# A change to a kernel

A Trainium2 kernel in raw Bass. Each change is traced through the code before it is run; then its result is given, and at the end why.

## The inputs

From the reference program:

~~~python
kernel_name = 'mk_conv_seq_d1_conv_nchw512_abba49'
_drawn_inputs = setup_inputs
def setup_inputs(seed: int = 0):
    np.random.seed(seed)
    _w = jnp.asarray
    def _rec_inputs():
        import jax
        import jax.numpy as jnp
        _gk = jax.random.key(seed)
        x = 7.22e-05 + 1 * jax.random.normal(jax.random.fold_in(_gk, 1), (16, 512, 32, 32), jnp.float32)
        return x
    x = _rec_inputs()
    def _L0_conv_setup():
        import jax, jax.numpy as jnp
        import numpy as np
        import math
        B, C, H, W = (16, 512, 32, 32)
        GROUPS = 32
        EPS = 1e-05
        def group_norm(x, w, b):
            Bx, Cx, Hx, Wx = x.shape
            xg = x.reshape(Bx, GROUPS, Cx // GROUPS, Hx, Wx)
            mean = xg.mean(axis=(2, 3, 4), keepdims=True)
            var = xg.var(axis=(2, 3, 4), keepdims=True)
            xg = (xg - mean) * jax.lax.rsqrt(var + EPS)
            xn = xg.reshape(Bx, Cx, Hx, Wx)
            return xn * w[None, :, None, None] + b[None, :, None, None]
        key = jax.random.key(seed)
        ks = jax.random.split(key, 4)
        x = jax.random.normal(ks[0], (B, C, H, W), dtype=jnp.float32)
        gn_w = jnp.ones((C,), dtype=jnp.float32)
        gn_b = jnp.zeros((C,), dtype=jnp.float32)
        qkv_w = jax.random.normal(ks[1], (3 * C, C), dtype=jnp.float32) * (1.0 / math.sqrt(C))
        qkv_b = jnp.zeros((3 * C,), dtype=jnp.float32)
        out_w = jax.random.normal(ks[2], (C, C), dtype=jnp.float32) * (1.0 / math.sqrt(C))
        out_b = jnp.zeros((C,), dtype=jnp.float32)
        return {'x': x, 'gn_w': gn_w, 'gn_b': gn_b, 'qkv_w': qkv_w, 'qkv_b': qkv_b, 'out_w': out_w, 'out_b': out_b}
    _L0_conv_all = _L0_conv_setup()
    _L0_conv_in = {k: v for k, v in _L0_conv_all.items() if k in ('gn_w', 'gn_b', 'qkv_w', 'qkv_b', 'out_w', 'out_b', )}
    del _L0_conv_all
    return {
        "x": x,
        "L0_conv_gn_w": _L0_conv_in["gn_w"],
        "L0_conv_gn_b": _L0_conv_in["gn_b"],
        "L0_conv_qkv_w": _L0_conv_in["qkv_w"],
        "L0_conv_qkv_b": _L0_conv_in["qkv_b"],
        "L0_conv_out_w": _L0_conv_in["out_w"],
        "L0_conv_out_b": _L0_conv_in["out_b"],
    }
def setup_inputs(seed=0):
    import zlib
    import numpy as np
    out = dict(_drawn_inputs(seed))
    spreads = {'L0_conv_gn_w': (1.0, 0.6),
     'L0_conv_gn_b': (0.0, 0.1),
     'L0_conv_qkv_b': (0.0, 0.1),
     'L0_conv_out_b': (0.0, 0.1)}
    factors = {}
    for name, (base, spread) in spreads.items():
        noise = np.random.default_rng([zlib.crc32(name.encode()), seed]).standard_normal(out[name].shape)
        drawn = base * np.exp(spread * noise) if base else spread * noise
        out[name] = jnp.asarray(drawn.astype(out[name].dtype))
    for name, factor in factors.items():
        out[name] = (out[name] * factor).astype(out[name].dtype)
    return out
~~~

## The kernel

This version passes the check below. Lines that stand in the diff are not repeated here, as marked.

~~~python
from contextlib import ExitStack
import numpy as np
import concourse.bass as bass
# ... lines 4 to 9 stand in the diff
P = 128
B, C, H, W = 16, 512, 32, 32
N = H * W
GROUPS = 32
EPS = 1e-5
SCALE = 1.0 / float(C) ** 0.5
CT = C // P
MT = N // P
HALF = 512
NB = N // HALF
RING = 3
UNITS = NB * CT + MT + NB * MT
DMA = 16
T0 = 0
S0 = T0 + NB * CT
V0 = S0 + MT
S1 = V0 + MT
SCORES = (S0, S1)
BQ, BK, BV, GW, GB, BO = (CT * i for i in range(6))
def attention_kernel(nc, x, wq, wk, wv, wo_t, cols, block_avg, out):
    x_v = x.rearrange("b (k p) n -> b p k n", p=P)
    out_v = out.rearrange("b (k p) n -> b p k n", p=P)
    w_v = [[w.rearrange("(k p) n -> p k n", p=P) for w in pair] for pair in ((wk, wq), (wv, wo_t))]
    ctx = ExitStack()
    with ctx:
        def sb(name, shape, dt=FP32):
            return ctx.enter_context(nc.sbuf_tensor(name, shape, dt))
        def ps(name, shape):
            return ctx.enter_context(nc.psum_tensor(name, shape, FP32))
        def sem(name):
            return ctx.enter_context(nc.semaphore(name))
        xs = sb("xs", [P, 2, CT, N])
        h_hi, h_lo = (sb(f"h_{s}", [P, CT, N], FP32R) for s in ("hi", "lo"))
        t_hi, t_lo = (sb(f"t_{s}", [P, CT, N], FP32R) for s in ("hi", "lo"))
        v_hi, v_lo = (sb(f"v_{s}", [P, MT, C], FP32R) for s in ("hi", "lo"))
        p_hi, p_lo = (sb(f"p_{s}", [P, MT, HALF], FP32R) for s in ("hi", "lo"))
        g_hi, g_lo = (sb(f"g_{s}", [P, CT, C], FP32R) for s in ("hi", "lo"))
        u_hi, u_lo = (sb(f"u_{s}", [P, CT, C], FP32R) for s in ("hi", "lo"))
        stage = sb("stage", [P, MT + 1, HALF])
        colpart = sb("colpart", [P, HALF])
        colall = sb("colall", [P, HALF])
        inv = sb("inv", [P, HALF])
# ... lines 52 to 59 stand in the diff
            sb(n, [P, CT]) for n in ("gmean", "dmean", "spread", "veps", "rstd", "h_scale", "shift", "h_bias",
                                     "minus_half"))
# ... lines 62 to 74 stand in the diff
        product_bank = ([ring[:, 2, :], ring[:, 0, :], ring[:, 1, :], av[:, 0, :]],
# ... lines 76 to 82 stand in the diff
        s_first = [sem(f"first_image_loaded{k}") for k in range(CT)]
        s_x = [sem(f"x_loaded{i}") for i in range(2)]
# ... lines 85 to 96 stand in the diff
        s_kbc = sem("keybias_copied")
        s_mean, s_var = sem("group_mean_done"), sem("group_var_done")
        s_pused = sem("p_tile_used")
        s_bank = sem("av_bank_done")
        s_thi, s_tlo = sem("t_hi_done"), sem("t_lo_done")
        s_vhi, s_vlo = sem("v_hi_done"), sem("v_lo_done")
        s_copied = sem("scores_copied")
        s_sub = sem("max_subtracted")
        s_exp = sem("exp_done")
        s_phi, s_plo = sem("p_hi_done"), sem("p_lo_done")
        s_maxh, s_maxp = sem("max_first_tiles"), sem("max_by_partition")
        s_sumh, s_sump = sem("sum_first_tiles"), sem("sum_by_partition")
        s_maxall, s_sumall = sem("max_all"), sem("sum_all")
        s_inv = sem("inverse_done")
        s_scaled, s_result = sem("output_scaled"), sem("result_done")
        s_stats, s_aggr = sem("stats_done"), sem("channel_stats_done")
        s_norm = sem("norm_step")
# ... lines 114 to 120 stand in the diff
            eng.wait_ge(sem, count)
            eng.sem_inc(s_carrier, 1)
        block = ctx.enter_context(nc.Block())
        @block.sync
        def _(sp):
            sp.dma_start(col[:, :], cols).then_inc(s_col, DMA)
            sp.dma_start(avg[:, :], block_avg).then_inc(s_col, DMA)
            for k in range(CT):
# ... lines 129 to 142 stand in the diff
                if load:
                    sp.wait_ge(s_stored[par], (b - par) * DMA + 2 * DMA)
                    sp.dma_start(xs[:, par, :, :], x_v[b + 2]).then_inc(s_x[par], DMA)
            with sp.Fori(0, B - 3, 2) as b:
# ... lines 147 to 155 stand in the diff
                nc.tensor.matmul(ps_out, st_hi, m_hi, start=first, stop=False)
                nc.tensor.matmul(ps_out, st_hi, m_lo, start=False, stop=False)
                return nc.tensor.matmul(ps_out, st_lo, m_hi, start=False, stop=last)
            def unit(j, stat, mov):
                for k in range(CT):
# ... lines 161 to 167 stand in the diff
                    cs = slice(i * P, (i + 1) * P)
                    a = three(product_bank[w][i], w_hi[w][:, 2 * k, cs], w_lo[w][:, 2 * k, cs],
# ... lines 170 to 183 stand in the diff
            def group_var(n):
                pe.wait_ge(s_norm, n * NORM + 4)
                nc.tensor.matmul(ps_var, avg[:, :], spread[:, :], start=True, stop=True).then_inc(s_var, 1)
            pe.wait_ge(s_col, 2 * DMA)
            group_mean(0)
            weight_product(0, 0)
            group_var(0)
# ... lines 191 to 204 stand in the diff
                for m in range(MT):
                    if m in during:
                        during[m]()
                    pe.wait_ge(s_plo, b * (2 * MT) + MT * nb + m + 1)
                    for c in range(CT):
                        if nb == 1 and m == 0:
                            pe.wait_ge(s_scaled, b * (2 * CT) + c + 1)
                        cs = slice(c * P, (c + 1) * P)
                        a = three(av[:, c, :], v_hi[:, m, cs], v_lo[:, m, cs], p_hi[:, m, :], p_lo[:, m, :],
                                  m == 0, m == MT - 1)
                        if m == MT - 1:
                            a.then_inc(s_bank, 1)
                    if nb == 0 and m < MT - 1:
                        a.then_inc(s_pused, 1)
            def image(b, more):
                pe.wait_ge(s_hlo, b * CT + CT)
                for j in range(NB * CT):
                    half, i = j // CT, j % CT
                    if j >= RING:
                        pe.wait_ge(s_tlo, b * 8 + j - RING + 1)
                    unit(T0 + j,
                         lambda k: (g_hi[:, k, i * P:(i + 1) * P], g_lo[:, k, i * P:(i + 1) * P]),
# ... lines 227 to 238 stand in the diff
                        j = SCORES[nb] + m
                        if nb == 0 and m in (0, CT):
                            pe.wait_ge(s_tlo, b * 8 + m + CT)
                        if nb == 0 and m < RING:
                            pe.wait_ge(s_tlo, b * 8 + 8 - RING + m + 1)
                        elif nb == 1 and m < RING:
                            pe.wait_ge(s_vlo, b * 8 + 8 - RING + m + 1)
                        else:
                            pe.wait_ge(s_copied, b * (2 * MT) + MT * nb + m - RING + 1)
                        unit(j,
                             lambda k: (t_hi[:, k, m * P:(m + 1) * P], t_lo[:, k, m * P:(m + 1) * P]),
                             lambda k: (h_hi[:, k, nb * HALF:(nb + 1) * HALF],
                                        h_lo[:, k, nb * HALF:(nb + 1) * HALF]))
                scores(0)
                pe.wait_ge(s_prod_lo, 2 * CT)
                for m in range(MT):
                    if m < RING:
                        pe.wait_ge(s_copied, b * (2 * MT) + MT - RING + m + 1)
                    else:
                        pe.wait_ge(s_vlo, b * 8 + m - RING + 1)
                    unit(V0 + m,
                         lambda k: (h_hi[:, k, m * P:(m + 1) * P], h_lo[:, k, m * P:(m + 1) * P]),
                         lambda k: (u_hi[:, k, :], u_lo[:, k, :]))
                scores(1)
                pe.wait_ge(s_vlo, b * 8 + 8)
                output_half(b, 0, {2: lambda: group_mean(b + 1), 4: lambda: group_var(b + 1)} if more else {})
                output_half(b, 1)
            with pe.Fori(0, B - 1) as b:
                image(b, True)
            image(B - 1, False)
        @block.scalar
        def _(act):
            def part_hi(out, ps_in, bias=0.0):
                return nc.scalar.activation(out, ps_in, ACT.Identity, bias=bias)
            def weight_part(w, k):
                act.wait_ge(s_w[w][k], 2 * DMA)
                nc.scalar.activation(w_hi[w][:, 2 * k:2 * k + 2, :], raw[:, k, :, :], ACT.Copy).then_inc(s_whi, 1)
            def product_part(w, i):
                act.wait_ge(s_prod, w * CT + i + 1)
                part_hi(product_hi[w][:, i, :], product_bank[w][i]).then_inc(s_prod_hi, 1)
            def normed(n, par, k, first=False):
                if k == 0:
                    act.wait_ge(s_norm, n * NORM + NORM)
                    if not first:
                        act.wait_ge(s_sumh, n * 2)
                        act.wait_ge(s_plo, n * (2 * MT) - MT // 2)
                elif k >= 2:
                    act.wait_ge(s_hlo, n * CT + k - 1)
                    act.wait_ge(s_hdot, n * CT + k - 1)
                for out, done in ((h_full[k % 2], s_hf), (h_hi[:, k, :], s_hhi)):
                    nc.scalar.activation(out, xs[:, par, k, :], ACT.Identity, bias=h_bias[:, k:k + 1],
                                         scale=h_scale[:, k:k + 1]).then_inc(done, 1)
            for k in range(CT):
                weight_part(0, k)
            normed(0, 0, 0, True)
            normed(0, 0, 1)
            weight_part(1, 0)
            weight_part(1, 1)
            product_part(0, 0)
            weight_part(1, 2)
            weight_part(1, 3)
            for i in range(1, CT):
                product_part(0, i)
            normed(0, 0, 2)
# ... lines 303 to 309 stand in the diff
                    act.wait_ge(s_unit, b * UNITS + SCORES[nb] + m + 1)
                    if nb == 1 and m in (0, MT // 2):
                        act.wait_ge(s_plo, b * (2 * MT) + m + MT // 2)
                        act.wait_ge(s_sumh if m == 0 else s_sump, b * 2 + 1)
                    nc.scalar.activation(stage[:, m, :], ring[:, (SCORES[nb] + m) % RING, :], ACT.Identity,
                                         bias=keybias[:, m:m + 1]).then_inc(s_copied, 1)
            def exponential(b, nb, m):
                act.wait_ge(s_sub, b * (2 * MT) + MT * nb + m + 1)
                nc.scalar.activation(stage[:, m, :], stage[:, m, :], ACT.Exp, scale=SCALE).then_inc(s_exp, 1)
            def p_part(b, nb, m):
                act.wait_ge(s_exp, b * (2 * MT) + MT * nb + m + 1)
                if nb == 1:
                    if m < MT - 1:
                        act.wait_ge(s_pused, b * (MT - 1) + m + 1)
                    else:
                        act.wait_ge(s_bank, b * (2 * CT) + CT)
                nc.scalar.activation(p_hi[:, m, :], stage[:, m, :], ACT.Copy).then_inc(s_phi, 1)
            def v_part(b, m):
                act.wait_ge(s_unit, b * UNITS + V0 + m + 1)
                part_hi(v_hi[:, m, :], ring[:, (V0 + m) % RING, :]).then_inc(s_vhi, 1)
            def image(b, par, more):
                for j in range(NB * CT):
                    half, i = j // CT, j % CT
# ... lines 333 to 343 stand in the diff
                    v_part(b, m)
                for m in range(MT):
                    exponential(b, 0, m)
                    if m + 2 < MT:
                        v_part(b, m + 2)
                    p_part(b, 0, m)
                copy_scores(b, 1)
                exponential(b, 1, 0)
                for m in range(MT):
                    if m + 1 < MT:
                        exponential(b, 1, m + 1)
                    p_part(b, 1, m)
                if more:
                    for k in range(CT):
                        normed(b + 1, 1 - par, k)
            with act.Fori(0, B - 3, 2) as b:
                image(b, 0, True)
                image(b + 1, 1, True)
            image(B - 2, 0, True)
            image(B - 1, 1, False)
        @block.gpsimd
        def _(pool):
            nc.gpsimd.memset(minus_half[:, :], -0.5).then_inc(s_half, 1)
            pool.wait_ge(s_half, 1)
            pool.wait_ge(s_bb, 2)
            nc.gpsimd.partition_all_reduce(bqk[:, :], bb_sum[:, :], P, bass.bass_isa.ReduceOp.add).then_inc(s_bqk, 1)
            def inverse_deviation(n):
                pool.wait_ge(s_norm, n * NORM + 5)
                nc.gpsimd.tensor_tensor(rstd[:, :], veps[:, :], minus_half[:, :], ALU.pow).then_inc(s_rstd, 1)
            def h_part(n, k):
                pool.wait_ge(s_hf, n * CT + k + 1)
                pool.wait_ge(s_hhi, n * CT + k + 1)
                nc.gpsimd.tensor_tensor(h_lo[:, k, :], h_full[k % 2], h_hi[:, k, :].bitcast(FP32),
                                        ALU.subtract).then_inc(s_hlo, 1)
            def over_partitions(b, nb, op, ready, done):
# ... lines 379 to 386 stand in the diff
                over_partitions(b, 1, bass.bass_isa.ReduceOp.max, s_maxp, s_maxall)
                if more:
                    inverse_deviation(b + 1)
                    for k in range(CT):
                        h_part(b + 1, k)
                over_partitions(b, 1, bass.bass_isa.ReduceOp.add, s_sump, s_sumall)
            with pool.Fori(0, B - 1) as b:
                image(b, True)
# ... lines 395 to 414 stand in the diff
                                        product_hi[w][:, i, :].bitcast(FP32), ALU.subtract).then_inc(s_prod_lo, 1)
            def channel_stats(n, par, loaded=None):
                if loaded is not None:
                    dve.wait_ge(s_x[par], loaded)
                for k in range(CT):
                    if loaded is None:
                        dve.wait_ge(s_first[k], DMA)
                    for s in range(NB):
                        nc.vector.bn_stats(stats[:, k, s, :],
                                           xs[:, par, k, s * HALF:(s + 1) * HALF]).then_inc(s_stats, 1)
                lone_wait(dve, s_stats, (n + 1) * (CT * NB))
                for k in range(CT):
                    nc.vector.bn_aggr(mv[:, k, :], stats[:, k, :, :].rearrange("p s e -> p (s e)")).then_inc(s_aggr, 1)
            def about_mean(n):
                at = n * NORM
                dve.wait_ge(s_mean, n + 1)
                nc.vector.tensor_copy(gmean[:, :], ps_mean).then_inc(s_norm, 1)
                nc.vector.tensor_tensor(dmean[:, :], ps_mean, mv[:, :, 0], ALU.subtract).then_inc(s_norm, 1)
                dve.wait_ge(s_norm, at + 2)
                nc.vector.tensor_tensor(shift[:, :], dmean[:, :], dmean[:, :], ALU.mult).then_inc(s_norm, 1)
                dve.wait_ge(s_norm, at + 3)
                nc.vector.tensor_tensor(spread[:, :], shift[:, :], mv[:, :, 1], ALU.add).then_inc(s_norm, 1)
            def variance(n):
                dve.wait_ge(s_var, n + 1)
                nc.vector.tensor_scalar(veps[:, :], ps_var, EPS, None, ALU.add).then_inc(s_norm, 1)
            def affine(n):
                at = n * NORM
                dve.wait_ge(s_rstd, n + 1)
                nc.vector.tensor_tensor(h_scale[:, :], rstd[:, :], col[:, GW:GW + CT], ALU.mult).then_inc(s_norm, 1)
                dve.wait_ge(s_norm, at + 6)
                nc.vector.tensor_tensor(shift[:, :], h_scale[:, :], gmean[:, :], ALU.mult).then_inc(s_norm, 1)
                dve.wait_ge(s_norm, at + 7)
                nc.vector.tensor_tensor(h_bias[:, :], col[:, GB:GB + CT], shift[:, :], ALU.subtract).then_inc(s_norm, 1)
            def dot_step(n, k):
                dve.wait_ge(s_hf, n * CT + k + 1)
                if k == 0:
                    nc.vector.tensor_scalar(h_dot, h_full[0], k_dir[:, 0:1], None, ALU.mult).then_inc(s_hdot, 1)
                else:
                    dve.wait_ge(s_hdot, n * CT + k)
# ... lines 454 to 489 stand in the diff
                    nc.vector.tensor_reduce(stage[:, MT, :], stage[:, 0:MT // 2, :].rearrange("p s n -> p n s"),
                                            AX.X, op).then_inc(half_done, 1)
                else:
                    dve.wait_ge(ready, b * (2 * MT) + MT * (nb + 1))
                    dve.wait_ge(half_done, b * 2 + nb + 1)
                    nc.vector.tensor_reduce(colpart[:, :], stage[:, MT // 2:MT + 1, :].rearrange("p s n -> p n s"),
                                            AX.X, op).then_inc(done, 1)
            def key_max(b, nb, first):
                over_tiles(b, nb, first, ALU.max, s_copied, s_maxh, s_maxp)
            def key_sum(b, nb, first):
                over_tiles(b, nb, first, ALU.add, s_exp, s_sumh, s_sump)
            def subtract_max(b, nb, m):
                if m == 0:
                    dve.wait_ge(s_maxall, b * 2 + nb + 1)
                nc.vector.tensor_tensor(stage[:, m, :], stage[:, m, :], colall[:, :], ALU.subtract).then_inc(s_sub, 1)
            def p_rest(b, nb, m):
                dve.wait_ge(s_phi, b * (2 * MT) + MT * nb + m + 1)
                nc.vector.tensor_tensor(p_lo[:, m, :], stage[:, m, :], p_hi[:, m, :].bitcast(FP32),
                                        ALU.subtract).then_inc(s_plo, 1)
            def v_rest(b, m):
                dve.wait_ge(s_vhi, b * 8 + m + 1)
                nc.vector.tensor_tensor(v_lo[:, m, :], ring[:, (V0 + m) % RING, :], v_hi[:, m, :].bitcast(FP32),
                                        ALU.subtract).then_inc(s_vlo, 1)
            def inverse(b, nb):
                dve.wait_ge(s_sumall, b * 2 + nb + 1)
                nc.vector.reciprocal(inv[:, :], colall[:, :]).then_inc(s_inv, 1)
            def scale_output(b, nb, c):
                dve.wait_ge(s_inv, b * 2 + nb + 1)
                dve.wait_ge(s_bank, b * (2 * CT) + CT * nb + c + 1)
                if c == 3:
                    dve.wait_ge(s_result, b * (2 * CT) + CT * nb + 1)
                nc.vector.tensor_tensor(scaled_at[c % 3], av[:, c, :], inv[:, :], ALU.mult).then_inc(s_scaled, 1)
            def add_input(b, par, nb, c):
                dve.wait_ge(s_scaled, b * (2 * CT) + CT * nb + c + 1)
# ... lines 524 to 536 stand in the diff
                    here = slice(half * HALF, (half + 1) * HALF)
                    dve.wait_ge(s_thi, b * 8 + j + 1)
                    nc.vector.scalar_tensor_tensor(t_lo[:, i, here], ring[:, (T0 + j) % RING, :], t_bias[:, i:i + 1],
                                                   t_hi[:, i, here].bitcast(FP32), ALU.add,
# ... lines 541 to 546 stand in the diff
                    v_rest(b, m)
                for m in range(MT):
                    subtract_max(b, 0, m)
                    if m >= 1:
                        p_rest(b, 0, m - 1)
                    if m + 2 < MT:
                        v_rest(b, m + 2)
                    if m == MT // 2 + 1:
                        key_sum(b, 0, True)
                p_rest(b, 0, MT - 1)
                key_sum(b, 0, False)
                dve.wait_ge(s_sump, b * 2 + 1)
                key_max(b, 1, True)
                inverse(b, 0)
                if more:
                    channel_stats(b + 1, 1 - par, (b - par) * (DMA // 2) + DMA)
                key_max(b, 1, False)
                if more:
                    about_mean(b + 1)
                subtract_max(b, 1, 0)
                subtract_max(b, 1, 1)
# ... lines 568 to 582 stand in the diff
                    dve.wait_ge(s_sump, b * 2 + 2)
# ... lines 584 to 590 stand in the diff
            image(B - 2, 0, True)
            image(B - 1, 1, False)
def kernel(x, L0_conv_gn_w, L0_conv_gn_b, L0_conv_qkv_w, L0_conv_qkv_b, L0_conv_out_w, L0_conv_out_b):
    import concourse.bacc as bacc
    from concourse.bass_utils import run_bass_kernel_spmd
    rows = np.concatenate([np.asarray(a).reshape(-1, P) for a in
                           (L0_conv_qkv_b, L0_conv_gn_w, L0_conv_gn_b, L0_conv_out_b)])
    arrays = {
        "x_in": np.ascontiguousarray(x).reshape(B, C, N),
        "wq": np.ascontiguousarray(L0_conv_qkv_w[0:C]),
        "wk": np.ascontiguousarray(L0_conv_qkv_w[C:2 * C]),
        "wv": np.ascontiguousarray(L0_conv_qkv_w[2 * C:3 * C]),
        "wo_t": np.ascontiguousarray(np.asarray(L0_conv_out_w).T),
        "cols": np.ascontiguousarray(rows.T),
        "block_avg": np.kron(np.eye(P * GROUPS // C), np.full((C // GROUPS,) * 2, GROUPS / C)).astype(np.float32),
    }
    nc = bacc.Bacc("TRN2", target_bir_lowering=False, num_devices=1, dynamic_dma_scratch_size=1024)
    ins = [nc.dram_tensor(n, a.shape, mybir.dt.from_np(a.dtype), kind="ExternalInput").ap() for n, a in arrays.items()]
    out = nc.dram_tensor("out", (B, C, N), FP32, kind="ExternalOutput").ap()
    attention_kernel(nc, *ins, out)
    r = run_bass_kernel_spmd(nc, [arrays], core_ids=[0])
    return r.results[0]["out"].reshape(B, C, H, W)
~~~

## The check

Each version is built for the chip and then run in the instruction-level simulator with its race detector on. The run must end, and the outputs must be finite and agree with the reference within bounds. A version can fail by a data race, a semaphore race, a deadlock, NaN or inf, wrong values, a read of memory that it has not written, or a refusal by the build. The simulator fills memory that was never written with NaN and refuses most reads of bytes that still belong to an earlier tile.

## Change 1, to the kernel above

~~~diff
--- before.py
+++ after.py
@@ -4,6 +4,7 @@
 from concourse import mybir
 FP32 = mybir.dt.float32
 FP32R = mybir.dt.float32r
+BF16 = mybir.dt.bfloat16
 ALU = mybir.AluOpType
 ACT = mybir.ActivationFunctionType
 AX = mybir.AxisListType
@@ -52,8 +53,7 @@
         scaled = sb("scaled", [P, 2, HALF])
         col = sb("col", [P, 6 * CT])
         avg = sb("avg", [P, P])
-        col_parts = sb("col_parts", [P, 3 * CT, 2], FP32R)
-        ones = sb("ones", [P, 2], FP32R)
+        ones, ones_bf = sb("ones", [P, 1]), sb("ones_bf", [P, 1], BF16)
         stats = sb("stats", [P, CT, NB, 6])
         mv = sb("mv", [P, CT, 2])
         gmean, dmean, spread, veps, rstd, h_scale, shift, h_bias, minus_half = (
@@ -62,13 +62,11 @@
         keybias = sb("keybias", [P, MT])
         t_bias, k_dir, out_bias = (sb(n, [P, CT]) for n in ("t_bias", "k_dir", "out_bias"))
         bb, bb_sum, bqk = sb("bb", [P, CT]), sb("bb_sum", [P, 1]), sb("bqk", [P, 1])
-        wo_bv = sb("wo_bv", [P, CT])
         ring = ps("ring", [P, RING, HALF])
         av = ps("av", [P, CT, HALF])
         small = ps("small", [P, HALF])
-        ps_keybias = small[:, 0:2 * MT].rearrange("p (m e) -> p m e", e=2)
-        ps_mean, ps_var = small[:, 16:16 + CT], small[:, 24:24 + CT]
-        ps_tb, ps_kd, ps_ob = (small[:, c:c + 2 * CT].rearrange("p (i e) -> p i e", e=2) for c in (32, 40, 48))
+        ps_keybias = small[:, 0:MT]
+        ps_mean, ps_var, ps_kd, ps_tb, ps_ob = (small[:, c:c + CT] for c in (16, 24, 32, 40, 48))
         raw = xs[:, 1, :, :].rearrange("p k n -> p (k n)").rearrange("p (k w n) -> p k w n", k=CT, w=2)
         w_hi, w_lo = (p_hi, v_hi), (p_lo, v_lo)
         product_hi, product_lo = (g_hi, u_hi), (g_lo, u_lo)
@@ -76,7 +74,8 @@
                         [ring[:, 2, :], av[:, 1, :], av[:, 2, :], av[:, 3, :]])
         h_full = [stage[:, 2 * q:2 * q + 2, :].rearrange("p a n -> p (a n)") for q in range(2)]
         h_dot = stage[:, 4:6, :].rearrange("p a n -> p (a n)")
-        dot_hi, dot_lo = (p[:, 0:2, :].rearrange("p a n -> p (a n)") for p in (p_hi, p_lo))
+        dot_part = [stage[:, 6 + i, :].bitcast(BF16) for i in range(3)]
+        weighted = [scaled[:, 0, :], scaled[:, 1, :], inv[:, :]]
         scaled_at = [scaled[:, 0, :], scaled[:, 1, :], colpart[:, :]]
         s_col = sem("cols_loaded")
         s_w = [[sem(f"weights{w}_loaded{k}") for k in range(CT)] for w in range(2)]
@@ -85,12 +84,13 @@
         s_stored = [sem(f"stored{i}") for i in range(2)]
         s_ones = sem("ones_set")
         s_half = sem("minus_half_set")
-        s_whi, s_wlo = sem("weights_hi_done"), sem("weights_lo_done")
+        s_whi = sem("weights_hi_done")
+        s_wlo = [sem(f"weights{w}_lo_done") for w in range(2)]
+        s_weighted = sem("rows_weighted")
         s_prod = sem("weight_product_done")
         s_prod_hi, s_prod_lo = sem("product_hi_done"), sem("product_lo_done")
-        s_colp = sem("col_parts_done")
         s_bb, s_bqk = sem("bias_dot_step"), sem("bias_dot_done")
-        s_vec = sem("weight_vectors_done")
+        s_vec = sem("weight_vector_done")
         s_vec_sb = sem("weight_vectors_copied")
         s_unit = sem("unit_done")
         s_kb = sem("keybias_summed")
@@ -114,7 +114,8 @@
         s_rstd = sem("rstd_done")
         s_hf, s_hhi, s_hlo = sem("h_full_done"), sem("h_hi_done"), sem("h_lo_done")
         s_hdot = sem("h_dot_step")
-        s_dhi, s_dlo = sem("dot_hi_done"), sem("dot_lo_done")
+        s_dpart = [sem(f"dot_part{i}_done") for i in range(3)]
+        s_drest = sem("dot_rest_done")
         s_carrier = sem("wait_carrier")
         NORM = 8
         def lone_wait(eng, sem, count):
@@ -129,14 +130,22 @@
                 sp.dma_start(xs[:, 0, k, :], x_v[0, :, k, :]).then_inc(s_first[k], DMA)
             for w in range(2):
                 if w:
-                    sp.wait_ge(s_wlo, CT)
+                    sp.wait_ge(s_wlo[0], CT)
+                    sp.wait_ge(s_weighted, 2 * CT)
                 for k in range(CT):
                     for i in range(2):
                         sp.dma_start(raw[:, k, i, :], w_v[w][i][:, k, :]).then_inc(s_w[w][k], DMA)
-            sp.wait_ge(s_wlo, 2 * CT)
+            sp.wait_ge(s_wlo[1], CT)
+            sp.wait_ge(s_weighted, 3 * CT)
             sp.dma_start(xs[:, 1, :, :], x_v[1]).then_inc(s_x[1], DMA)
-            def image(b, par, load):
+            def image(b, par, load, last=False):
                 for nb in range(NB):
+                    if last and nb == NB - 1:
+                        for c in range(CT):
+                            sp.wait_ge(s_result, b * (2 * CT) + CT * nb + c + 1)
+                            sp.dma_start(out_v[b, :, c, nb * HALF:(nb + 1) * HALF],
+                                         xs[:, par, c, nb * HALF:(nb + 1) * HALF]).then_inc(s_stored[par], DMA)
+                        continue
                     sp.wait_ge(s_result, b * (2 * CT) + CT * (nb + 1))
                     sp.dma_start(out_v[b, :, :, nb * HALF:(nb + 1) * HALF],
                                  xs[:, par, :, nb * HALF:(nb + 1) * HALF]).then_inc(s_stored[par], DMA)
@@ -147,9 +156,9 @@
                 image(b, 0, True)
                 image(b + 1, 1, True)
             image(B - 2, 0, False)
-            image(B - 1, 1, False)
-            for par in range(2):
-                sp.wait_ge(s_stored[par], B // 2 * 2 * DMA)
+            image(B - 1, 1, False, last=True)
+            sp.wait_ge(s_stored[0], B // 2 * 2 * DMA)
+            sp.wait_ge(s_stored[1], (B // 2 * 2 - 1 + CT) * DMA)
         @block.tensor
         def _(pe):
             def three(ps_out, st_hi, st_lo, m_hi, m_lo, first, last):
@@ -161,7 +170,7 @@
                     a = three(ring[:, j % RING, :], *stat(k), *mov(k), k == 0, k == CT - 1)
                 a.then_inc(s_unit, 1)
             def weight_product(w, k):
-                pe.wait_ge(s_wlo, w * CT + k + 1)
+                pe.wait_ge(s_wlo[w], k + 1)
                 for i in range(CT):
                     if w and k == 0 and i == 0:
                         pe.wait_ge(s_prod_lo, 1)
@@ -170,14 +179,12 @@
                               w_hi[w][:, 2 * k + 1, :], w_lo[w][:, 2 * k + 1, :], k == 0, k == CT - 1)
                     if k == CT - 1:
                         a.then_inc(s_prod, 1)
-            def weight_vector(dst, w, side, bias):
+            def weight_vector(v, dst):
+                pe.wait_ge(s_weighted, v * CT + CT)
                 for i in range(CT):
-                    for k in range(CT):
-                        for part in (w_hi, w_lo):
-                            a = nc.tensor.matmul(dst[:, i, :], part[w][:, 2 * k + side, i * P:(i + 1) * P],
-                                                 col_parts[:, bias + k, :], start=k == 0 and part is w_hi,
-                                                 stop=k == CT - 1 and part is w_lo)
-                return a
+                    a = nc.tensor.matmul(dst[:, i:i + 1], weighted[v][:, i * P:(i + 1) * P], ones[:, :],
+                                         start=True, stop=True)
+                a.then_inc(s_vec, 1)
             def group_mean(n):
                 pe.wait_ge(s_aggr, n * CT + CT)
                 nc.tensor.matmul(ps_mean, avg[:, :], mv[:, :, 0], start=True, stop=True).then_inc(s_mean, 1)
@@ -191,14 +198,13 @@
             for k in range(1, CT):
                 weight_product(0, k)
             pe.wait_ge(s_norm, 5)
-            pe.wait_ge(s_colp, 2)
-            weight_vector(ps_tb, 0, 1, BK)
-            weight_vector(ps_kd, 0, 0, BQ).then_inc(s_vec, 1)
+            pe.wait_ge(s_ones, 2)
+            weight_vector(0, ps_kd)
+            weight_vector(1, ps_tb)
             for k in range(CT):
                 weight_product(1, k)
             pe.wait_ge(s_vec_sb, 2)
-            weight_vector(ps_ob, 1, 1, BV).then_inc(s_vec, 1)
-            pe.wait_ge(s_ones, 1)
+            weight_vector(2, ps_ob)
             pe.wait_ge(s_vec_sb, 3)
             pe.wait_ge(s_prod_lo, CT + 1)
             def output_half(b, nb, during={}):
@@ -227,12 +233,12 @@
                          lambda k: (h_hi[:, k, half * HALF:(half + 1) * HALF],
                                     h_lo[:, k, half * HALF:(half + 1) * HALF]))
                     if j == CT:
-                        pe.wait_ge(s_dlo, b + 1)
+                        for part in range(3):
+                            pe.wait_ge(s_dpart[part], b + 1)
                         for m in range(MT):
-                            nc.tensor.matmul(ps_keybias[:, m, :], dot_hi[:, m * P:(m + 1) * P], ones[:, :],
-                                             start=True, stop=False)
-                            a = nc.tensor.matmul(ps_keybias[:, m, :], dot_lo[:, m * P:(m + 1) * P], ones[:, :],
-                                                 start=False, stop=True)
+                            for part in range(3):
+                                a = nc.tensor.matmul(ps_keybias[:, m:m + 1], dot_part[part][:, m * P:(m + 1) * P],
+                                                     ones_bf[:, :], start=part == 0, stop=part == 2)
                         a.then_inc(s_kb, 1)
                 def scores(nb):
                     for m in range(MT):
@@ -303,7 +309,7 @@
             normed(0, 0, 3)
             for i in range(CT):
                 product_part(1, i)
-            act.wait_ge(s_vec_sb, 4)
+            act.wait_ge(s_vec_sb, 2)
             act.wait_ge(s_bqk, 1)
             def copy_scores(b, nb):
                 for m in range(MT):
@@ -333,11 +339,14 @@
                     act.wait_ge(s_unit, b * UNITS + T0 + j + 1)
                     part_hi(t_hi[:, i, half * HALF:(half + 1) * HALF], ring[:, (T0 + j) % RING, :],
                             t_bias[:, i:i + 1]).then_inc(s_thi, 1)
-                    if j == 1:
+                    if j == 0:
                         act.wait_ge(s_hdot, b * CT + CT)
-                        nc.scalar.activation(dot_hi, h_dot, ACT.Copy).then_inc(s_dhi, 1)
+                        nc.scalar.activation(dot_part[0], h_dot, ACT.Copy).then_inc(s_dpart[0], 1)
+                    if j == 2:
+                        act.wait_ge(s_drest, b + 1)
+                        nc.scalar.activation(dot_part[1], h_dot, ACT.Copy).then_inc(s_dpart[1], 1)
                 act.wait_ge(s_kb, b + 1)
-                nc.scalar.activation(keybias[:, :], ps_keybias[:, :, 0], ACT.Identity, bias=bqk[:, :]).then_inc(s_kbc, 1)
+                nc.scalar.activation(keybias[:, :], ps_keybias, ACT.Identity, bias=bqk[:, :]).then_inc(s_kbc, 1)
                 act.wait_ge(s_kbc, b + 1)
                 copy_scores(b, 0)
                 for m in range(2):
@@ -379,8 +388,14 @@
                 lone_wait(pool, ready, b * 2 + nb + 1)
                 nc.gpsimd.partition_all_reduce(colall[:, :], colpart[:, :], P, op).then_inc(done, 1)
             inverse_deviation(0)
+            h_part(0, 0)
+            h_part(0, 1)
             for k in range(CT):
-                h_part(0, k)
+                pool.wait_ge(s_whi, CT + k + 1)
+                nc.gpsimd.tensor_tensor(w_lo[1][:, 2 * k:2 * k + 2, :], raw[:, k, :, :],
+                                        w_hi[1][:, 2 * k:2 * k + 2, :].bitcast(FP32), ALU.subtract).then_inc(s_wlo[1], 1)
+            h_part(0, 2)
+            h_part(0, 3)
             def image(b, more):
                 over_partitions(b, 0, bass.bass_isa.ReduceOp.max, s_maxp, s_maxall)
                 over_partitions(b, 0, bass.bass_isa.ReduceOp.add, s_sump, s_sumall)
@@ -395,20 +410,26 @@
             image(B - 1, False)
         @block.vector
         def _(dve):
-            nc.vector.memset(ones[:, :].bitcast(FP32), 1.0).then_inc(s_ones, 1)
+            nc.vector.memset(ones[:, :], 1.0).then_inc(s_ones, 1)
+            nc.vector.memset(ones_bf[:, :], 1.0).then_inc(s_ones, 1)
             dve.wait_ge(s_col, 2 * DMA)
-            biases = col[:, BQ:BQ + 3 * CT]
-            nc.vector.tensor_copy(col_parts[:, :, 0], biases).then_inc(s_colp, 1)
-            dve.wait_ge(s_colp, 1)
-            nc.vector.tensor_tensor(col_parts[:, :, 1], biases, col_parts[:, :, 0].bitcast(FP32),
-                                    ALU.subtract).then_inc(s_colp, 1)
             nc.vector.tensor_tensor(bb[:, :], col[:, BQ:BQ + CT], col[:, BK:BK + CT], ALU.mult).then_inc(s_bb, 1)
             dve.wait_ge(s_bb, 1)
             nc.vector.tensor_reduce(bb_sum[:, :], bb[:, :], AX.X, ALU.add).then_inc(s_bb, 1)
-            def weight_rest(w, k):
-                dve.wait_ge(s_whi, w * CT + k + 1)
-                nc.vector.tensor_tensor(w_lo[w][:, 2 * k:2 * k + 2, :], raw[:, k, :, :],
-                                        w_hi[w][:, 2 * k:2 * k + 2, :].bitcast(FP32), ALU.subtract).then_inc(s_wlo, 1)
+            def weight_rest(k):
+                dve.wait_ge(s_whi, k + 1)
+                nc.vector.tensor_tensor(w_lo[0][:, 2 * k:2 * k + 2, :], raw[:, k, :, :],
+                                        w_hi[0][:, 2 * k:2 * k + 2, :].bitcast(FP32), ALU.subtract).then_inc(s_wlo[0], 1)
+            def weighted_rows(v, w, side, bias):
+                for k in range(CT):
+                    dve.wait_ge(s_w[w][k], 2 * DMA)
+                    rows, by = raw[:, k, side, :], col[:, bias + k:bias + k + 1]
+                    if k == 0:
+                        a = nc.vector.tensor_scalar(weighted[v], rows, by, None, ALU.mult)
+                    else:
+                        dve.wait_ge(s_weighted, v * CT + k)
+                        a = nc.vector.scalar_tensor_tensor(weighted[v], rows, by, weighted[v], ALU.mult, ALU.add)
+                    a.then_inc(s_weighted, 1)
             def product_rest(w, i):
                 dve.wait_ge(s_prod_hi, w * CT + i + 1)
                 nc.vector.tensor_tensor(product_lo[w][:, i, :], product_bank[w][i],
@@ -454,36 +475,37 @@
                     nc.vector.scalar_tensor_tensor(h_dot, h_full[k % 2], k_dir[:, k:k + 1], h_dot, ALU.mult,
                                                    ALU.add).then_inc(s_hdot, 1)
             def dot_rest(n):
-                dve.wait_ge(s_dhi, n + 1)
-                nc.vector.tensor_tensor(dot_lo, h_dot, dot_hi.bitcast(FP32), ALU.subtract).then_inc(s_dlo, 1)
+                dve.wait_ge(s_dpart[0], n + 1)
+                nc.vector.tensor_tensor(h_dot, h_dot, dot_part[0], ALU.subtract).then_inc(s_drest, 1)
+            def dot_last(n):
+                dve.wait_ge(s_dpart[1], n + 1)
+                nc.vector.tensor_tensor(dot_part[2], h_dot, dot_part[1], ALU.subtract).then_inc(s_dpart[2], 1)
             channel_stats(0, 0)
-            weight_rest(0, 0)
+            weight_rest(0)
             about_mean(0)
-            weight_rest(0, 1)
+            weight_rest(1)
             variance(0)
-            weight_rest(0, 2)
+            weight_rest(2)
             affine(0)
-            weight_rest(0, 3)
-            weight_rest(1, 0)
-            weight_rest(1, 1)
-            product_rest(0, 0)
-            weight_rest(1, 2)
-            weight_rest(1, 3)
-            for i in range(1, CT):
+            weight_rest(3)
+            weighted_rows(0, 0, 0, BQ)
+            weighted_rows(1, 0, 1, BK)
+            for i in range(CT):
                 product_rest(0, i)
-            dve.wait_ge(s_vec, 1)
-            nc.vector.tensor_reduce(t_bias[:, :], ps_tb, AX.X, ALU.add).then_inc(s_vec_sb, 1)
-            nc.vector.tensor_reduce(k_dir[:, :], ps_kd, AX.X, ALU.add).then_inc(s_vec_sb, 1)
+            dve.wait_ge(s_vec, 2)
+            nc.vector.tensor_copy(k_dir[:, :], ps_kd).then_inc(s_vec_sb, 1)
+            nc.vector.tensor_copy(t_bias[:, :], ps_tb).then_inc(s_vec_sb, 1)
             dve.wait_ge(s_vec_sb, 2)
-            for k in range(CT):
-                dot_step(0, k)
+            dot_step(0, 0)
+            dot_step(0, 1)
+            weighted_rows(2, 1, 1, BV)
+            dot_step(0, 2)
+            dot_step(0, 3)
             for i in range(CT):
                 product_rest(1, i)
-            dve.wait_ge(s_vec, 2)
-            nc.vector.tensor_reduce(wo_bv[:, :], ps_ob, AX.X, ALU.add).then_inc(s_vec_sb, 1)
+            dve.wait_ge(s_vec, 3)
+            nc.vector.tensor_tensor(out_bias[:, :], ps_ob, col[:, BO:BO + CT], ALU.add).then_inc(s_vec_sb, 1)
             dve.wait_ge(s_vec_sb, 3)
-            nc.vector.tensor_tensor(out_bias[:, :], wo_bv[:, :], col[:, BO:BO + CT], ALU.add).then_inc(s_vec_sb, 1)
-            dve.wait_ge(s_vec_sb, 4)
             def over_tiles(b, nb, first, op, ready, half_done, done):
                 if first:
                     dve.wait_ge(ready, b * (2 * MT) + MT * nb + MT // 2)
@@ -524,13 +546,6 @@
                 here = xs[:, par, c, nb * HALF:(nb + 1) * HALF]
                 nc.vector.scalar_tensor_tensor(here, scaled_at[c % 3], out_bias[:, c:c + 1], here, ALU.add,
                                                ALU.add).then_inc(s_result, 1)
-            def results(b, par, nb):
-                for c in range(3):
-                    scale_output(b, nb, c)
-                add_input(b, par, nb, 0)
-                scale_output(b, nb, 3)
-                for c in range(1, CT):
-                    add_input(b, par, nb, c)
             def image(b, par, more):
                 for j in range(NB * CT):
                     half, i = j // CT, j % CT
@@ -541,6 +556,8 @@
                                                    ALU.subtract).then_inc(s_tlo, 1)
                     if j == 1:
                         dot_rest(b)
+                    if j == 3:
+                        dot_last(b)
                 key_max(b, 0, True)
                 key_max(b, 0, False)
                 for m in range(2):
@@ -568,15 +585,20 @@
                 for m in range(2, MT):
                     subtract_max(b, 1, m)
                     p_rest(b, 1, m - 2)
-                    if more and m == 6:
+                    if more and m == 4:
                         variance(b + 1)
-                    if m == MT // 2 + 1:
+                    if m == MT - 2:
                         key_sum(b, 1, True)
                 if more:
                     affine(b + 1)
+                for c in range(3):
+                    scale_output(b, 0, c)
+                add_input(b, par, 0, 0)
+                scale_output(b, 0, 3)
                 p_rest(b, 1, MT - 2)
-                results(b, par, 0)
                 p_rest(b, 1, MT - 1)
+                for c in range(1, CT):
+                    add_input(b, par, 0, c)
                 dve.wait_ge(s_result, b * (2 * CT) + 3)
                 key_sum(b, 1, False)
                 if more:
@@ -584,7 +606,12 @@
                     for k in range(CT):
                         dot_step(b + 1, k)
                 inverse(b, 1)
-                results(b, par, 1)
+                for c in range(3):
+                    scale_output(b, 1, c)
+                add_input(b, par, 1, 0)
+                scale_output(b, 1, 3)
+                for c in range(1, CT):
+                    add_input(b, par, 1, c)
             with dve.Fori(0, B - 3, 2) as b:
                 image(b, 0, True)
                 image(b + 1, 1, True)
~~~

### Trace

1. The hunks, in order.
 - `BF16` is added. `col_parts` and `wo_bv` go; `ones` becomes fp32 [P,1] and `ones_bf` bf16 [P,1] is new.
 - PSUM `small` is recut: keybias 0..7, mean 16, var 24, kd 32, tb 40, ob 48, one column per value.
 - `dot_part` lies on `stage` slots 6, 7, 8 as bf16; `weighted` lies on `scaled[0]`, `scaled[1]`, `inv`.
 - Semaphores: `s_wlo` is split by weight set; `s_weighted`, `s_dpart[3]`, `s_drest` are new; `s_colp`, `s_dhi`, `s_dlo` go.
 - SP: new waits before both reloads of `raw`; the last half image is stored in four pieces.
 - PE: `weight_vector` takes four fp32 matmuls; keybias takes three bf16 parts.
 - ACT: `s_vec_sb` wait 4 becomes 2; dot parts at j = 0 and 2.
 - Pool: takes over `w_lo[1]`.
 - DVE: `weighted_rows`, `dot_last`, new prologue order, `variance` at m = 4, `key_sum(b, 1, True)` at m = 6, `results` split around the last `p_rest` calls.

2. Operands. `raw` is [P,4,2,512], so `rows` is [P,512], the shape of `scaled[:, 0, :]` and `inv`. `by` is [P,1] fp32. The matmul takes [P,128] fp32 with [P,1] fp32 into [128,1] of fp32 PSUM; `avg` with `mv` is already an fp32 pair. The keybias matmul has both operands bf16. A slot of 512 fp32 viewed as bf16 is 1024 elements, the shape of `h_dot`, and slice `m * P` ends at 1024. Pool touches only SBUF. SBUF use shrinks by the removed 96-byte and 16-byte tensors against a few bytes added, so no sum is needed.

3. Values of the vectors. Before, `ps_kd` was set 0, side 0 with BQ, `ps_tb` side 1 with BK, `ps_ob` set 1, side 1 with BV. The new calls `(0, 0, 0, BQ)`, `(1, 0, 1, BK)`, `(2, 1, 1, BV)` match. Row p accumulates raw[p,k,n] times bias[k*128+p] over k, and the matmul with ones sums over p. `k_dir` takes `ps_kd`, `t_bias` takes `ps_tb`. Each column is one complete start/stop matmul, so the bank-wide clearing of `has_written` that the Trainium skill's PSUM page describes harms no open group.

4. Is `raw` reloaded too early? Set 1 waits `s_wlo[0]` = 4 and `s_weighted` = 8. The first covers DVE's subtracts and, through `s_whi`, ACT's reads; the second covers both weighted sums of set 0. `x_v[1]` waits `s_wlo[1]` = 4 (Pool, behind ACT) and `s_weighted` = 12. All readers are covered. The running sum waits `v * CT + k`: for v = 2, k = 1 that is 9, reached by k = 0's increment. Closed.

5. Does the prologue cycle? DVE: `weight_rest(0..3)` with the statistics between, then `weighted_rows(0)` and `(1)`, giving `s_weighted` 8. SP then loads set 1. ACT: `weight_part(0,*)`, `normed` 0 and 1 after `s_norm` 8, `weight_part(1,0)`, `(1,1)`, `product_part(0,0)`, the other two parts, `product_part(0,1..3)`. PE finishes `weight_product(0,*)` on `s_wlo[0]` alone. DVE's `product_rest(0,0..3)` therefore gets `s_prod_hi` 4. PE then needs `s_norm` 5, `s_ones` 2, `s_weighted` 4 and 8, all met; `s_vec` becomes 2, and DVE copies both vectors. `dot_step(0,0)` gives `s_hdot` 1, which `normed(0,0,2)` needs along with `s_hlo` 1.
 Pool does `h_part` 0 and 1, then waits `s_whi` 5 to 8, which ACT issues before `normed(0,0,2)`. It then serves h 2 and 3. PE's `weight_product(1,k)` waits `s_wlo[1]` k+1 from Pool. `weight_vector(2)` needs `s_weighted` 12, issued after `dot_step(0,1)`. `s_vec` 3 follows, then `s_vec_sb` 3. No cycle.

6. Can PE write `small` while DVE reads it? `ps_var` is read before `s_norm` 5, which PE waits for. DVE reads kd and tb only at `s_vec` 2, after both were written, and PE writes ob only after `s_vec_sb` 2. DVE reads ob at `s_vec` 3; PE goes on only at `s_vec_sb` 3. ACT's weaker wait of 2 still covers `t_bias`; `out_bias` is used on DVE, after its own wait of 3, and ACT's first read of `small` waits `s_kb`. Closed.

7. Do the borrowed buffers clash? `inv` and `scaled` are read by PE before `s_vec` 3, which DVE waits for before image 0 rewrites them. `v_lo` is now written by Pool; PE reads it after `s_wlo[1]`, and `v_rest` rewrites it after `s_vhi`, behind PE's V0 unit. Pool's reads of `v_hi` are ordered before ACT's rewrite by the same chain.

8. `stage` 6, 7, 8 across images. In image b ACT writes slot 6 after `s_hdot` b*4+4. That increment is issued behind DVE's wait for `s_sump` b*2 (the printed `b * 2 + 2` for the previous image), so the last `key_sum`, reading slots 4..8, is done. `p_rest` of m = 6 and 7 stands before it, and `s_result` +3 was waited for after those instructions. The Trainium skill's VectorE/ScalarE queues are strict FIFO, and that `s_result` increment comes from `add_input` 2, behind both `p_rest`. ACT's own reads in `p_part` were waited for through `s_phi`. Slot 8 is written by `dot_last` after the same `s_sump`. Afterwards `copy_scores(b, 0)` starts behind `s_kbc`, which is behind `s_kb`, so PE has read all three parts; `key_max` writes slot 8 only after `s_copied`. Closed.

9. The dot chain, image 0. ACT j = 0: `s_dpart[0]` 1. DVE after t_lo 1: `dot_rest` rewrites `h_dot` only then, `s_drest` 1. ACT j = 2 waits that and makes part 1. DVE after t_lo 3: `dot_last`, with `s_dpart[1]` implying the in-place subtract ended. PE unit 4 needs `s_tlo` 2, then the three parts; ACT and DVE reach them with units 0..3 alone. Each column's three matmuls run start, middle, stop before the next column starts. Three bf16 parts hold about 24 bits, so precision stays. In b = 7 all counts scale by b. Closed.

10. The tail of a DVE image. `variance(b+1)` at m = 4 needs PE's `group_var`, at m = 4 of `output_half(b, 0)`; that needs nb = 0 `s_plo`, all issued, and `s_norm` +4 from `about_mean`, issued earlier. Before it DVE does `p_rest(b,1,0..2)`, whose `s_pused` 1..3 come from PE before m = 4. `key_sum(b,1,True)` at m = 6 needs four exps only. `scale_output(b,0,*)` needs `s_bank` b*8+4, independent of the nb = 1 `p_rest`. c = 3 waits `s_result` +1, supplied by `add_input` 0 just before. c = 2 writes `colpart`, whose Pool reader finished at `s_maxall`. `add_input` 1..3 precede `key_sum(b,1,False)`, whose rewrite of `colpart` waits `s_result` +3. ACT's `p_part(b,1,7)` waits `s_bank` b*8+4, already coming. Closed.

11. Stores. For b = 15, nb = 1, SP waits 125 to 128 on `s_result`, each being the c piece's own increment. `s_stored[1]` totals 14 for seven images, one, then four: 19, equal to 16 - 1 + 4. `s_stored[0]` totals 16. No load follows the last image, so no intermediate count is disturbed.

12. Weighing. No fault was found. The riskiest new access is ACT's write of `dot_part[0]` and `dot_part[1]` over slots 6 and 7 that DVE read late in the previous image; `act.wait_ge(s_hdot, b * CT + CT)` closes it, behind DVE's `s_sump` wait. Some doubt remains over the builder's handling of the size-changing `bitcast` and of the 2-byte tensor `ones_bf`. The forecast is a pass.

Verdict before the run: it passes the check (chance of passing: 87 in 100).

### Result

The version passed the check.

## Why change 1 passed

A near version failed with a data race:

~~~text
PsumBankConflict: PSUM bank conflict (core 0): DVE READ(small) and the earlier PE WRITE(small) both use PSUM bank 7, partitions 0-31, and nothing orders them: the earlier instruction is PE instruction #58 and engine DVE is only synchronized with PE instructions through #54.
Prior Instruction I-230 :  PE Matmult out=[dt.float32@small_set+43:[[512, 128], [1, 1]]] in=[dt.float32@ones_set:[[1, 128], [1, 1]], dt.float32@scaled_set+896:[[1024, 128], [1, 128]]] start_tensor_calc=True stop_tensor_calc=True tile_size=(128, 128) tile_position=(0, 0)  update:S[weight_vector_done]++1
[cut]
~~~

From that version to this one:

~~~diff
--- before.py
+++ after.py
@@ -493,7 +493,6 @@
             for i in range(CT):
                 product_rest(0, i)
-            dve.wait_ge(s_vec, 1)
+            dve.wait_ge(s_vec, 2)
             nc.vector.tensor_copy(k_dir[:, :], ps_kd).then_inc(s_vec_sb, 1)
-            dve.wait_ge(s_vec, 2)
             nc.vector.tensor_copy(t_bias[:, :], ps_tb).then_inc(s_vec_sb, 1)
             dve.wait_ge(s_vec_sb, 2)
~~~

The tightest place is PSUM bank 7, `small`. `weight_vector(0, ps_kd)` and `weight_vector(1, ps_tb)` run back to back on PE and write columns 32..35 and 40..43 of that bank. DVE copies out `ps_kd` first, and with different columns it looks safe to read as soon as the first vector is done.

What keeps it right is `dve.wait_ge(s_vec, 2)` standing before `nc.vector.tensor_copy(k_dir[:, :], ps_kd)`: both vectors are complete before DVE touches the bank, and PE's next write there, `weight_vector(2, ps_ob)`, waits for `s_vec_sb` 2.

The near version had `dve.wait_ge(s_vec, 1)` there. Its message names a PE write at `small_set+43`, the last column of `ps_tb`, from `scaled_set+896`, which is `weighted[1]` with i = 3. PE instruction #58 is four matmuls past #54, the last one DVE had waited for. The DVE read is likely the `ps_kd` copy, since the `ps_tb` copy stood behind `s_vec` 2.

The deciding rule, that two engines must be ordered per bank and 32-partition quadrant and not per column, comes from the message and from the Trainium skill's PSUM page.

On a chip. No chip run of this version is shown, and a pass in the simulator leaves that open.

The trace in hindsight. The forecast was right. Step 6 decided it: "DVE reads kd and tb only at `s_vec` 2, after both were written" is exactly the order that the near version lacked, although step 12 ranked the `stage` overlay as riskier.

Step 5 is false in "PE finishes `weight_product(0,*)` on `s_wlo[0]` alone": `group_var(0)` stands after `weight_product(0, 0)` and waits for `s_norm` 4. DVE supplies that in `about_mean(0)`, which needs only `s_mean` 1, so there is still no cycle.

The result settles the doubts of step 12 over the size-changing `bitcast` and `ones_bf`: the build accepted both. No step named a second fault.

To carry over. When a change places several small PE results in one PSUM bank and splits their completion counts, check that the first DVE read waits for every PE write to that bank and 32-partition quadrant that does not itself wait for the read, not only for the columns it reads.
